# A change to a kernel

A Trainium2 kernel in Tile for eight cores. Each change is traced through the code before it is run; then its result is given, and at the end why.

## The inputs

From the reference program:

~~~python
kernel_name = 'mk_flamingo_gated_d1_seqx_r4_f8da83'
~~~

The reference program's inputs, by name, type and shape, before any split over the cores:

~~~text
x: bfloat16 [64, 128, 256]
ctx_1024: bfloat16 [64, 128, 256]
g_xattn: bfloat16 [1]
g_ffn: bfloat16 [1]
L0_ffn_w_router: bfloat16 [256, 16]
L0_ffn_b_router: bfloat16 [16]
L0_ffn_w1: bfloat16 [1024, 256]
L0_ffn_b1: bfloat16 [1024]
L0_ffn_w2: bfloat16 [256, 1024]
L0_ffn_b2: bfloat16 [256]
~~~

## The kernel

This version passes the check below.

~~~python
import numpy as np
from concourse import bass, mybir
from concourse.libnrt import get_dma_mask_from_physical, logical_to_physical_core_id, PhysicalAddress
BF = mybir.dt.bfloat16
F32 = mybir.dt.float32
ALU = mybir.AluOpType
AF = mybir.ActivationFunctionType
ENG = mybir.EngineType
NB, S, D, H, NH, NE = 8, 128, 256, 1024, 16, 16
NC = 8
BIG = -1.0e30
def input_shard_spec():
    sh = (("core_a", "core_b", "hbm"), None, None)
    return {"x": sh, "ctx_1024": sh}
def _consts(nc):
    import ml_dtypes
    ident = np.eye(128, dtype=np.float32)
    p = np.arange(128)
    par = np.stack([(p // 16) % 2 == 0, (p // 16) % 2 == 1], axis=1).astype(np.float32)
    ind = np.zeros((16, H), np.float32)
    for e in range(NE):
        ind[e, 64 * e:64 * (e + 1)] = 1.0
    return (
        nc.inline_tensor(ident.astype(ml_dtypes.bfloat16), "ident_c"),
        nc.inline_tensor(par, "par_c"),
        nc.inline_tensor(ind.astype(ml_dtypes.bfloat16), "ind_c"),
    )
def kernel(tc, ins, outs):
    nc = tc.nc
    out = outs[0]
    x_d, c_d = ins["x"], ins["ctx_1024"]
    ident_d, par_d, ind_d = _consts(nc)
    with (
        tc.sbuf_pool(name="const", bufs=1) as cp,
        tc.sbuf_pool(name="work", bufs=3) as wp,
        tc.sbuf_pool(name="pt", bufs=3) as ptp,
        tc.psum_pool(name="ps", bufs=2) as sp,
        tc.psum_pool(name="pm", bufs=4) as mp,
    ):
        ident = cp.tile([128, 128], BF, name="ident")
        par = cp.tile([128, 2], F32, name="par")
        ind = cp.tile([128, H], BF, name="ind")
        mks = [cp.tile([128, 128], BF, name=f"mk{i}") for i in range(3)]
        xt = [cp.tile([128, 2, D], BF, name=f"x{i}") for i in range(4)]
        vt = [cp.tile([128, 2, D + 16], BF, name=f"v{i}") for i in range(4)]
        w1n = cp.tile([128, 8, D], BF, name="w1n")
        w2n = cp.tile([128, 2, H], BF, name="w2n")
        wr = cp.tile([128, 2, NE], BF, name="wr")
        br = cp.tile([128, NE], BF, name="br")
        b2 = cp.tile([128, D], BF, name="b2")
        g = cp.tile([128, 2], BF, name="g")
        xv = x_d[:, :, :].rearrange("b s d -> s b d")
        cv = c_d[:, :, :].rearrange("b s d -> s b d")
        nc.gpsimd.memset(ind[:], 0.0)
        nc.sync.dma_start(out=xt[0][:, 0, :], in_=xv[:, 0, :])
        nc.sync.dma_start(out=ident[:], in_=ident_d[:, :])
        nc.sync.dma_start(out=vt[0][:, :, 0:D], in_=cv[:, 0:2, :])
        nc.sync.dma_start(out=par[:], in_=par_d[:, :])
        nc.sync.dma_start(out=xt[0][:, 1, :], in_=xv[:, 1, :])
        nc.sync.dma_start(out=w1n[:], in_=ins["L0_ffn_w1"][:, :].rearrange("(c p) d -> p c d", p=128))
        nc.sync.dma_start(out=xt[1][:], in_=xv[:, 2:4, :])
        nc.sync.dma_start(out=vt[1][:, :, 0:D], in_=cv[:, 2:4, :])
        nc.sync.dma_start(out=g[:, 0:1], in_=ins["g_xattn"][:].unsqueeze(0).to_broadcast([128, 1]))
        nc.sync.dma_start(out=g[:, 1:2], in_=ins["g_ffn"][:].unsqueeze(0).to_broadcast([128, 1]))
        nc.sync.dma_start(out=wr[:], in_=ins["L0_ffn_w_router"][:, :].rearrange("(c p) e -> p c e", p=128))
        nc.sync.dma_start(out=w2n[:], in_=ins["L0_ffn_w2"][:, :].rearrange("(c p) h -> p c h", p=128))
        nc.sync.dma_start(out=xt[2][:], in_=xv[:, 4:6, :])
        nc.sync.dma_start(out=br[:], in_=ins["L0_ffn_b_router"][:].unsqueeze(0).to_broadcast([128, NE]))
        nc.sync.dma_start(out=b2[:], in_=ins["L0_ffn_b2"][:].unsqueeze(0).to_broadcast([128, D]))
        nc.sync.dma_start(out=ind[1:17, :], in_=ind_d[:, :])
        nc.sync.dma_start(out=ind[0:1, :], in_=ins["L0_ffn_b1"][:].unsqueeze(0))
        nc.sync.dma_start(out=vt[2][:, :, 0:D], in_=cv[:, 4:6, :])
        nc.sync.dma_start(out=xt[3][:], in_=xv[:, 6:8, :])
        nc.sync.dma_start(out=vt[3][:, :, 0:D], in_=cv[:, 6:8, :])
        tg = cp.tile([128, 2], F32, name="tg")
        eps = cp.tile([128, 1], F32, name="eps")
        ones = cp.tile([128, 128], BF, name="ones")
        wrf = cp.tile([128, 2, NE], F32, name="wrf")
        wrh = cp.tile([128, 2, 2, NE], BF, name="wrh")
        w1T = cp.tile([128, 2, H], BF, name="w1T")
        w2T = cp.tile([128, 8, D], BF, name="w2T")
        recv = cp.tile([128, NC, NB, D], BF, name="recv")
        yo = [cp.tile([128, D], BF, name=f"yo{b}") for b in range(NB)]
        mv1 = [cp.tile([128, 2, 2], F32, name=f"mv1_{i}") for i in range(4)]
        nm1 = [cp.tile([128, 2], F32, name=f"nm1_{i}") for i in range(4)]
        rs1 = [cp.tile([128, 2], F32, name=f"rs1_{i}") for i in range(4)]
        xh = [cp.tile([128, D], BF, name=f"xh{b}") for b in range(NB)]
        def mtile(name):
            return mp.tile([128, 512], F32, name=name, tag="m")
        def mtile_bf(name):
            return mp.tile([128, 1024], BF, name=name, tag="m")
        def X(b):
            return xt[b // 2][:, b % 2, :]
        def V(b):
            return vt[b // 2][:, b % 2, :]
        st = {}
        def ln1_stats_v(i, js=(0, 1)):
            for j in js:
                s6 = wp.tile([128, 6], F32, name="s6")
                nc.vector.bn_stats(s6[:], xt[i][:, j, :])
                nc.vector.bn_aggr(mv1[i][:, j, :], s6[:])
            w = slice(js[0], js[-1] + 1)
            nc.vector.tensor_scalar(nm1[i][:, w], mv1[i][:, w, 0], -1.0, None, ALU.mult)
        def ln1_stats_a(i, js=(0, 1)):
            w = slice(js[0], js[-1] + 1)
            nc.scalar.activation(rs1[i][:, w], mv1[i][:, w, 1], AF.Ln, bias=eps[:])
            nc.scalar.activation(rs1[i][:, w], rs1[i][:, w], AF.Exp, scale=-0.5)
        def ln1_stats(i, js=(0, 1)):
            ln1_stats_v(i, js)
            ln1_stats_a(i, js)
        def mvn(v):
            if ("mvn", v) not in st:
                st["mvn", v] = wp.tile([128, 2, 2], F32, name="mvn")
            return st["mvn", v]
        def ln1_next(b):
            s6 = wp.tile([128, 6], F32, name="s6")
            nc.vector.bn_stats(s6[:], X(b))
            yield
            mv = mvn(b - 4)
            nc.vector.bn_aggr(mv[:, 1, :], s6[:])
            yield
            nm = wp.tile([128, 1], F32, name="nmn")
            nc.vector.tensor_scalar(nm[:], mv[:, 1, 0:1], -1.0, None, ALU.mult)
            st["nm", b] = nm
            yield
        def ln1_apply(b, eng):
            i, j = b // 2, b % 2
            if b >= 4:
                eng.tensor_scalar(xh[b][:], X(b), st.pop(("nm", b))[:], st.pop(("rs", b))[:], ALU.add, ALU.mult)
                return
            eng.tensor_scalar(xh[b][:], X(b), nm1[i][:, j:j + 1], rs1[i][:, j:j + 1], ALU.add, ALU.mult)
        def T_pe(b):
            p = mtile_bf("tq")
            for c in range(2):
                nc.tensor.transpose(p[:, 128 * c:128 * c + 128], xh[b][:, 128 * c:128 * c + 128], ident[:])
            for c in range(2):
                nc.tensor.transpose(p[:, 256 + 128 * c:384 + 128 * c], V(b)[:, 128 * c:128 * c + 128], ident[:])
            st["tq", b] = p
        def T_ev(b):
            p = st.pop(("tq", b))
            kT = wp.tile([128, 2, 128], BF, name="kT")
            qT = wp.tile([128, 2, 2, 128], BF, name="qT")
            pq = p[:, 0:256].rearrange("p (c q) -> p c q", c=2)
            nc.vector.tensor_scalar(qT[:, :, 0, :], pq, par[:, 0:1], None, ALU.mult)
            yield
            nc.vector.tensor_scalar(qT[:, :, 1, :], pq, par[:, 1:2], None, ALU.mult)
            yield
            nc.vector.tensor_copy(kT[:], p[:, 256:512].rearrange("p (c q) -> p c q", c=2))
            st["qk", b] = (qT, kT)
            yield
        def S_pe(b):
            qT, kT = st.pop(("qk", b))
            ss = [sp.tile([128, 8, 128], F32, name="s") for _ in range(2)]
            for c in range(2):
                for t in range(2):
                    for g2 in range(2):
                        r = 32 * (2 * t + g2)
                        nc.tensor.matmul(
                            ss[t][:, 4 * g2 + 2 * c:4 * g2 + 2 * c + 2, :],
                            lhsT=kT[r:r + 32, c, :], rhs=qT[r:r + 32, c, :, :],
                            start=True, stop=True, tile_position=(r, 0))
            for t in range(2):
                st["s", b, t] = ss[t]
        def S_exp(b, t):
            P = ptp.tile([128, 8, 128], BF, name=f"P{t}")
            nc.scalar.activation(P[:], st.pop(("s", b, t))[:], AF.Exp, scale=0.25)
            st["P", b, t] = P
        def S_mask(b, t):
            P = st["P", b, t]
            nc.gpsimd.affine_select(out=P[:], in_=P[:], pattern=[[0, 8], [1, 128]], compare_op=ALU.is_ge,
                                    fill=0.0, base=0, channel_multiplier=-1)
        def PV_pe(b, t):
            if t == 0:
                st["o", b] = mtile("o")
            o = st["o", b]
            P = st.pop(("P", b, t))
            for i in range(8):
                g2, c, eo = (i >> 2) & 1, (i >> 1) & 1, i & 1
                h = 8 * c + 2 * (2 * t + g2) + eo
                rhs = V(b)[:, 16 * h:D + 16].rearrange("p (n d) -> p n d", d=16)[:, ::(16 - h), :]
                nc.tensor.matmul(o[:, 32 * h:32 * h + 32], lhsT=P[:, i, :], rhs=rhs, start=True, stop=True)
        def PV_ev(b):
            o = st.pop(("o", b))
            ov = o[:].rearrange("p (h n d) -> p h n d", h=16, n=2)
            a = wp.tile([128, D], BF, name="a")
            rd = wp.tile([128, 16, 1], F32, name="rd")
            nc.vector.reciprocal(rd[:], ov[:, :, 1, 0:1])
            yield
            nc.vector.scalar_tensor_tensor(a[:].rearrange("p (h d) -> p h d", h=16), ov[:, :, 0, :], tg[:, 0:1],
                                           rd[:].to_broadcast([128, 16, 16]), ALU.mult, ALU.mult)
            yield
            x1 = wp.tile([128, D], BF, name="x1")
            nc.vector.tensor_tensor(x1[:], a[:], X(b), ALU.add)
            st["x1", b] = [x1]
            yield
            s6 = wp.tile([128, 6], F32, name="s6f")
            mv = mvn(b)
            nc.vector.bn_stats(s6[:], x1[:])
            yield
            nc.vector.bn_aggr(mv[:, 0, :], s6[:])
            st["x1", b] += [mv]
            yield
            x1b = wp.tile([128, D], BF, name="x1b")
            nc.vector.tensor_tensor(x1b[:], x1[:], b2[:], ALU.add)
            st["x1b", b] = x1b
            yield
        def PV_rs(b):
            mv = st["x1", b][1]
            n = 2 if b + 4 < NB else 1
            lnv = wp.tile([128, 2], F32, name="lnv")
            rr = wp.tile([128, 2], F32, name="rr")
            r2g = wp.tile([128, 1], F32, name="r2g")
            mk = mks[b % 3]
            nc.scalar.activation(lnv[:, 0:n], mv[:, 0:n, 1], AF.Ln, bias=eps[:])
            nc.scalar.activation(rr[:, 0:n], lnv[:, 0:n], AF.Exp, scale=-0.5)
            nc.scalar.activation(mk[:, 0:1], lnv[:, 0:1], AF.Exp, scale=0.5)
            nc.scalar.activation(mk[:, 32:33], mv[:, 0, 0:1], AF.Copy)
            nc.scalar.activation(r2g[:], rr[:, 0:1], AF.Copy, scale=tg[:, 1:2])
            r2 = rr[:, 0:1]
            if n == 2:
                st["rs", b + 4] = rr[:, 1:2]
            st["x1", b] += [r2, mk, r2g]
        def X_pe(b):
            x1 = st["x1", b][0]
            p = mtile_bf("tx")
            for c in range(2):
                nc.tensor.transpose(p[:, 128 * c:128 * c + 128], x1[:, 128 * c:128 * c + 128], ident[:])
            st["tx", b] = p
        def X_ev(b):
            xT = wp.tile([128, 2, 128], BF, name="xT")
            nc.vector.tensor_copy(xT[:], st.pop(("tx", b))[:, 0:256].rearrange("p (c q) -> p c q", c=2))
            st["xT", b] = xT
        def R_pe(b):
            xT = st["xT", b]
            lp = mtile("lp")
            for c in range(2):
                for l in range(2):
                    nc.tensor.matmul(lp[:, 0:16], lhsT=xT[:, c, :], rhs=wrh[:, l, c, :], start=(c + l == 0),
                                     stop=(c + l == 2))
            st["lp", b] = lp
        def R_ev(b):
            _, _, r2, mk, _ = st["x1", b]
            lg = wp.tile([128, 16], F32, name="lg")
            nc.vector.scalar_tensor_tensor(lg[:], st.pop(("lp", b))[:, 0:16], r2, br[:], ALU.mult, ALU.add)
            yield
            m8 = wp.tile([128, 8], F32, name="m8")
            nc.vector.max(m8[:], lg[:])
            yield
            nc.vector.tensor_scalar(mk[:, 1:17], lg[:], m8[:, 3:4], BIG, ALU.is_lt, ALU.mult)
            yield
        def M_pe(b):
            p = mtile_bf("mT")
            nc.tensor.transpose(p[:, 0:128], st["x1", b][3][:], ident[:])
            st["mT", b] = p
        def M_ev(b):
            mT = wp.tile([128, 128], BF, name="mTs")
            nc.vector.tensor_copy(mT[:], st.pop(("mT", b))[:, 0:128])
            st["mTs", b] = mT
        def F1_pe(b, half):
            xT, mT = st["xT", b], st["mTs", b]
            hp = mtile("hp")
            for jj in range(4):
                j = 4 * half + jj
                for c in range(2):
                    nc.tensor.matmul(hp[:, 128 * jj:128 * jj + 128], lhsT=w1T[:, c, 128 * j:128 * j + 128],
                                     rhs=xT[:, c, :], start=(c == 0), stop=False)
                nc.tensor.matmul(hp[:, 128 * jj:128 * jj + 128], lhsT=ind[:, 128 * j:128 * j + 128], rhs=mT[:],
                                 start=False, stop=True)
            st["hp", b, half] = hp
        def F1_ev(b, half):
            hT = wp.tile([128, 4, 128], BF, name=f"hT{half}")
            nc.scalar.activation(hT[:], st.pop(("hp", b, half))[:].rearrange("p (j q) -> p j q", j=4), AF.Relu)
            st["hT", b, half] = hT
        def F2_pe(b, half):
            if half == 0:
                st["y", b] = mtile("y")
            hT = st.pop(("hT", b, half))
            for jj in range(4):
                j = 4 * half + jj
                nc.tensor.matmul(st["y", b][:, 0:256], lhsT=hT[:, jj, :], rhs=w2T[:, j, :], start=(j == 0), stop=(j == 7))
        def F2_ev(b):
            _, _, _, _, r2g = st.pop(("x1", b))
            nc.vector.scalar_tensor_tensor(yo[b][:], st.pop(("y", b))[:, 0:256], r2g[:], st.pop(("x1b", b))[:], ALU.mult, ALU.add)
        def W1(c):
            p = mtile_bf("tw")
            for j in range(8):
                nc.tensor.transpose(p[:, 128 * j:128 * j + 128], w1n[:, j, 128 * c:128 * c + 128], ident[:])
            nc.vector.tensor_copy(w1T[:, c, :], p[:])
        def W2(j2):
            p = mtile_bf("tw")
            for jj in range(4):
                j = 4 * j2 + jj
                for c in range(2):
                    nc.tensor.transpose(p[:, 256 * jj + 128 * c:256 * jj + 128 * c + 128],
                                        w2n[:, c, 128 * j:128 * j + 128], ident[:])
            nc.scalar.copy(w2T[:, 4 * j2:4 * j2 + 4, :], p[:].rearrange("p (j d) -> p j d", j=4))
        def WS():
            for k in range(2):
                p = mtile("ws")
                for c in range(2):
                    nc.tensor.matmul(p[:], lhsT=ones[:], rhs=w1T[:, c, 512 * k:512 * k + 512], start=(c == 0),
                                     stop=(c == 1))
                nc.scalar.activation(ind[32:33, 512 * k:512 * k + 512], p[32:33, :], AF.Copy, scale=-256.0)
        def WR():
            p = mtile("wc")
            for c in range(2):
                nc.tensor.matmul(p[:, 0:16], lhsT=ones[:], rhs=wr[:, c, :], start=(c == 0), stop=(c == 1))
            for c in range(2):
                nc.vector.tensor_tensor(wrf[:, c, :], wr[:, c, :], p[:, 0:16], ALU.subtract)
            nc.vector.tensor_copy(wrh[:, 0, :, :], wrf[:])
            nc.vector.tensor_tensor(wrh[:, 1, :, :], wrf[:], wrh[:, 0, :, :], ALU.subtract)
        def gates():
            nc.vector.tensor_scalar(tg[:], tg[:], 1.0, None, ALU.add)
            nc.vector.reciprocal(tg[:], tg[:])
            nc.vector.tensor_scalar(tg[:], tg[:], -2.0, 1.0, ALU.mult, ALU.add)
            nc.vector.tensor_scalar(b2[:], b2[:], tg[:, 1:2], None, ALU.mult)
        ovw = out[:, :, :].rearrange("(r b) s d -> s r b d", r=NC)
        phys = [logical_to_physical_core_id(n) for n in range(128)]
        def send(b):
            for arm in tc.SwitchCoreId([ENG.Pool, ENG.SP], n=128):
                r = arm.logical % 8
                root = phys[arm.logical - r]
                if r:
                    pa = PhysicalAddress.from_phys(root)
                    cc.remote_dma(recv[:, r, b, :], yo[b][:], remote_sem=cc.sems[b], pid=pa.pnc,
                                  routing_id=pa.rid, dma_engine_mask=get_dma_mask_from_physical(int(arm), root))
                else:
                    if b == 0:
                        cc.wait_entry_barrier(synchronizes=[])
                    nc.sync.dma_start(out=ovw[:, 0, b, :], in_=yo[b][:])
                    inc = sum(bin(get_dma_mask_from_physical(phys[arm.logical + q], root)).count("1")
                              for q in range(1, 8))
                    cc.wait_inc(cc.sems[b], inc, acquire=[recv[:, 1:8, b, :]])
                    nc.sync.dma_start(out=ovw[:, 1:8, b, :], in_=recv[:, 1:8, b, :])
        with tc.collective(replica_groups=[list(range(8))], shared_outs=[recv[:]], sems=NB) as cc:
            with tc.manual_schedule(engines={ENG.PE, ENG.Activation, ENG.DVE, ENG.Pool}):
                nc.vector.memset(eps[:], 1e-5)
                for m in mks:
                    nc.gpsimd.memset(m[:], 0.0)
                nc.vector.memset(ones[:], 1.0 / 256)
                nc.scalar.preload_act_table_set("natural_log_exp_and_others")
                for i in range(4):
                    nc.gpsimd.memset(vt[i][:, :, D:D + 16], 1.0)
                def go(g, n=9):
                    for _ in range(n):
                        if next(g, 1):
                            break
                ln1_stats(0, (0,))
                ln1_apply(0, nc.vector)
                T_pe(0)
                go(T_ev(0))
                S_pe(0)
                S_exp(0, 0)
                S_mask(0, 0)
                ln1_stats(0, (1,))
                ln1_stats_v(1)
                W1(0)
                ln1_apply(1, nc.vector)
                S_exp(0, 1)
                S_mask(0, 1)
                T_pe(1)
                go(T_ev(1))
                ln1_stats_a(1)
                ln1_apply(2, nc.gpsimd)
                nc.scalar.activation(tg[:], g[:], AF.Exp, scale=2.0)
                gates()
                W1(1)
                S_pe(1)
                S_exp(1, 0)
                S_mask(1, 0)
                S_exp(1, 1)
                ln1_apply(3, nc.gpsimd)
                S_mask(1, 1)
                WR()
                go(ln1_next(4))
                PV_pe(0, 0)
                PV_pe(0, 1)
                T_pe(2)
                pv = PV_ev(0)
                te = T_ev(2)
                go(pv, 2)
                go(te, 1)
                go(pv, 1)
                W2(0)
                X_pe(0)
                go(te, 1)
                go(pv, 1)
                X_ev(0)
                go(te, 1)
                go(pv, 1)
                PV_rs(0)
                R_pe(0)
                re = R_ev(0)
                S_pe(2)
                S_exp(2, 0)
                S_mask(2, 0)
                S_exp(2, 1)
                go(ln1_next(5))
                go(re, 1)
                T_pe(3)
                te = T_ev(3)
                W2(1)
                go(te, 1)
                go(re, 1)
                go(te, 1)
                go(re, 1)
                go(te, 1)
                go(pv)
                WS()
                M_pe(0)
                M_ev(0)
                for v in range(1, NB + 1):
                    hv, hs, ht = v < NB, v + 2 < NB, v + 3 < NB
                    pv = te = re = iter(())
                    if hv:
                        PV_pe(v, 0)
                        PV_pe(v, 1)
                        pv = PV_ev(v)
                    go(pv, 3)
                    F1_pe(v - 1, 0)
                    F1_ev(v - 1, 0)
                    if v + 3 < NB:
                        ln1_apply(v + 3, nc.gpsimd)
                    if v + 1 < NB:
                        S_mask(v + 1, 1)
                    if v >= 2:
                        send(v - 2)
                    if hs:
                        S_pe(v + 2)
                    if hv:
                        X_pe(v)
                        go(pv, 2)
                        X_ev(v)
                        PV_rs(v)
                    if v + 5 < NB:
                        go(ln1_next(v + 5))
                    F1_pe(v - 1, 1)
                    F1_ev(v - 1, 1)
                    if hv:
                        R_pe(v)
                        re = R_ev(v)
                    if hs:
                        S_exp(v + 2, 0)
                        S_mask(v + 2, 0)
                        S_exp(v + 2, 1)
                    if ht:
                        T_pe(v + 3)
                        te = T_ev(v + 3)
                    go(re, 1)
                    go(te, 1)
                    go(re, 1)
                    go(te, 1)
                    go(re, 1)
                    go(te, 1)
                    go(pv)
                    F2_pe(v - 1, 0)
                    F2_pe(v - 1, 1)
                    if hv:
                        M_pe(v)
                        M_ev(v)
                    F2_ev(v - 1)
                send(NB - 1)
~~~

## The check

Each version is built for the chip and then run in the instruction-level simulator with its race detector on. The run must end, and the outputs must be finite and agree with the reference within bounds. A version can fail by a data race, a semaphore race, a deadlock, NaN or inf, wrong values, a read of memory that it has not written, or a refusal by the build. The simulator fills memory that was never written with NaN and refuses most reads of bytes that still belong to an earlier tile. Tile gives a tile its slot at its first write; tiles of one tag take their slots in the order in which the code first writes them, while other ready work may be reordered; a deadlock over slots is found when the kernel is built.

## Change 1, to the kernel above

~~~diff
--- before.py
+++ after.py
@@ -35,7 +35,7 @@
         tc.sbuf_pool(name="work", bufs=3) as wp,
         tc.sbuf_pool(name="pt", bufs=3) as ptp,
         tc.psum_pool(name="ps", bufs=2) as sp,
-        tc.psum_pool(name="pm", bufs=4) as mp,
+        tc.psum_pool(name="pm", bufs=1) as mp,
     ):
         ident = cp.tile([128, 128], BF, name="ident")
         par = cp.tile([128, 2], F32, name="par")
@@ -85,10 +85,11 @@
         nm1 = [cp.tile([128, 2], F32, name=f"nm1_{i}") for i in range(4)]
         rs1 = [cp.tile([128, 2], F32, name=f"rs1_{i}") for i in range(4)]
         xh = [cp.tile([128, D], BF, name=f"xh{b}") for b in range(NB)]
-        def mtile(name):
-            return mp.tile([128, 512], F32, name=name, tag="m")
-        def mtile_bf(name):
-            return mp.tile([128, 1024], BF, name=name, tag="m")
+        bank = {"o": "a", "tx": "a", "lp": "a", "mT": "a", "hp0": "b", "tq": "b", "hp1": "c", "y": "d"}
+        def mtile(name, tag=None):
+            return mp.tile([128, 512], F32, name=name, tag=tag or bank[name])
+        def mtile_bf(name, tag=None):
+            return mp.tile([128, 1024], BF, name=name, tag=tag or bank[name])
         def X(b):
             return xt[b // 2][:, b % 2, :]
         def V(b):
@@ -213,13 +214,15 @@
             mk = mks[b % 3]
             nc.scalar.activation(lnv[:, 0:n], mv[:, 0:n, 1], AF.Ln, bias=eps[:])
             nc.scalar.activation(rr[:, 0:n], lnv[:, 0:n], AF.Exp, scale=-0.5)
-            nc.scalar.activation(mk[:, 0:1], lnv[:, 0:1], AF.Exp, scale=0.5)
-            nc.scalar.activation(mk[:, 32:33], mv[:, 0, 0:1], AF.Copy)
-            nc.scalar.activation(r2g[:], rr[:, 0:1], AF.Copy, scale=tg[:, 1:2])
             r2 = rr[:, 0:1]
             if n == 2:
                 st["rs", b + 4] = rr[:, 1:2]
             st["x1", b] += [r2, mk, r2g]
+            yield
+            nc.scalar.activation(mk[:, 0:1], lnv[:, 0:1], AF.Exp, scale=0.5)
+            nc.scalar.activation(mk[:, 32:33], mv[:, 0, 0:1], AF.Copy)
+            nc.scalar.activation(r2g[:], rr[:, 0:1], AF.Copy, scale=tg[:, 1:2])
+            yield
         def X_pe(b):
             x1 = st["x1", b][0]
             p = mtile_bf("tx")
@@ -258,7 +261,7 @@
             st["mTs", b] = mT
         def F1_pe(b, half):
             xT, mT = st["xT", b], st["mTs", b]
-            hp = mtile("hp")
+            hp = mtile(f"hp{half}")
             for jj in range(4):
                 j = 4 * half + jj
                 for c in range(2):
@@ -282,12 +285,12 @@
             _, _, _, _, r2g = st.pop(("x1", b))
             nc.vector.scalar_tensor_tensor(yo[b][:], st.pop(("y", b))[:, 0:256], r2g[:], st.pop(("x1b", b))[:], ALU.mult, ALU.add)
         def W1(c):
-            p = mtile_bf("tw")
+            p = mtile_bf("tw", "cd"[c])
             for j in range(8):
                 nc.tensor.transpose(p[:, 128 * j:128 * j + 128], w1n[:, j, 128 * c:128 * c + 128], ident[:])
             nc.vector.tensor_copy(w1T[:, c, :], p[:])
         def W2(j2):
-            p = mtile_bf("tw")
+            p = mtile_bf("tw", "cd"[j2])
             for jj in range(4):
                 j = 4 * j2 + jj
                 for c in range(2):
@@ -296,13 +299,13 @@
             nc.scalar.copy(w2T[:, 4 * j2:4 * j2 + 4, :], p[:].rearrange("p (j d) -> p j d", j=4))
         def WS():
             for k in range(2):
-                p = mtile("ws")
+                p = mtile("ws", "cd"[k])
                 for c in range(2):
                     nc.tensor.matmul(p[:], lhsT=ones[:], rhs=w1T[:, c, 512 * k:512 * k + 512], start=(c == 0),
                                      stop=(c == 1))
                 nc.scalar.activation(ind[32:33, 512 * k:512 * k + 512], p[32:33, :], AF.Copy, scale=-256.0)
         def WR():
-            p = mtile("wc")
+            p = mtile("wc", "a")
             for c in range(2):
                 nc.tensor.matmul(p[:, 0:16], lhsT=ones[:], rhs=wr[:, c, :], start=(c == 0), stop=(c == 1))
             for c in range(2):
@@ -347,59 +350,57 @@
                             break
                 ln1_stats(0, (0,))
                 ln1_apply(0, nc.vector)
+                ln1_stats(0, (1,))
                 T_pe(0)
                 go(T_ev(0))
+                ln1_apply(1, nc.vector)
                 S_pe(0)
                 S_exp(0, 0)
                 S_mask(0, 0)
-                ln1_stats(0, (1,))
-                ln1_stats_v(1)
-                W1(0)
-                ln1_apply(1, nc.vector)
                 S_exp(0, 1)
                 S_mask(0, 1)
                 T_pe(1)
+                ln1_stats_v(1)
                 go(T_ev(1))
                 ln1_stats_a(1)
                 ln1_apply(2, nc.gpsimd)
+                W1(0)
+                S_pe(1)
                 nc.scalar.activation(tg[:], g[:], AF.Exp, scale=2.0)
-                gates()
-                W1(1)
-                S_pe(1)
                 S_exp(1, 0)
                 S_mask(1, 0)
                 S_exp(1, 1)
                 ln1_apply(3, nc.gpsimd)
                 S_mask(1, 1)
-                WR()
-                go(ln1_next(4))
+                gates()
+                W1(1)
                 PV_pe(0, 0)
                 PV_pe(0, 1)
+                pv = PV_ev(0)
+                go(pv, 3)
                 T_pe(2)
-                pv = PV_ev(0)
                 te = T_ev(2)
-                go(pv, 2)
-                go(te, 1)
-                go(pv, 1)
+                WR()
                 W2(0)
                 X_pe(0)
                 go(te, 1)
-                go(pv, 1)
                 X_ev(0)
-                go(te, 1)
-                go(pv, 1)
-                PV_rs(0)
+                go(te)
+                S_pe(2)
+                go(ln1_next(4))
+                go(pv, 2)
+                rs = PV_rs(0)
+                go(rs, 1)
                 R_pe(0)
                 re = R_ev(0)
-                S_pe(2)
                 S_exp(2, 0)
                 S_mask(2, 0)
-                S_exp(2, 1)
-                go(ln1_next(5))
                 go(re, 1)
                 T_pe(3)
                 te = T_ev(3)
                 W2(1)
+                go(rs, 1)
+                S_exp(2, 1)
                 go(te, 1)
                 go(re, 1)
                 go(te, 1)
@@ -407,11 +408,12 @@
                 go(te, 1)
                 go(pv)
                 WS()
+                go(ln1_next(5))
                 M_pe(0)
                 M_ev(0)
                 for v in range(1, NB + 1):
                     hv, hs, ht = v < NB, v + 2 < NB, v + 3 < NB
-                    pv = te = re = iter(())
+                    pv = te = re = rs = iter(())
                     if hv:
                         PV_pe(v, 0)
                         PV_pe(v, 1)
@@ -423,19 +425,21 @@
                         ln1_apply(v + 3, nc.gpsimd)
                     if v + 1 < NB:
                         S_mask(v + 1, 1)
-                    if v >= 2:
-                        send(v - 2)
+                    if v >= 3:
+                        send(v - 3)
                     if hs:
                         S_pe(v + 2)
                     if hv:
                         X_pe(v)
                         go(pv, 2)
                         X_ev(v)
-                        PV_rs(v)
-                    if v + 5 < NB:
-                        go(ln1_next(v + 5))
+                        rs = PV_rs(v)
+                        go(rs, 1)
+                    if v >= 2:
+                        F2_ev(v - 2)
                     F1_pe(v - 1, 1)
                     F1_ev(v - 1, 1)
+                    go(rs, 1)
                     if hv:
                         R_pe(v)
                         re = R_ev(v)
@@ -458,5 +462,8 @@
                     if hv:
                         M_pe(v)
                         M_ev(v)
-                    F2_ev(v - 1)
+                    if v + 5 < NB:
+                        go(ln1_next(v + 5))
+                F2_ev(NB - 1)
+                send(NB - 2)
                 send(NB - 1)
~~~

### Trace

1. The diff, in order.
   - `pm` goes from `bufs=4` with one tag `"m"` to `bufs=1` with tags a, b, c, d.
   - `bank` maps o, tx, lp, mT to a; hp0, tq to b; hp1 to c; y to d.
   - `PV_rs` becomes a generator. `lnv`, `rr` and the appends come first; `mk` columns 0 and 32 and `r2g` come after a `yield`.
   - `F1_pe` names its tile `hp0` or `hp1`.
   - `W1`, `W2` and `WS` take tags c then d; `WR` takes a.
   - The prologue is reordered (`ln1_stats(0,(1,))`, `W1`, `gates`, `WR`, `ln1_next`, `S_exp(2,1)`).
   - In the loop, `send(v - 3)` replaces `send(v - 2)`, `F2_ev(v - 2)` moves to mid-trip, `ln1_next(v + 5)` moves to the trip's end, and `F2_ev(NB - 1)` and `send(NB - 2)` are added to the tail.

2. PSUM space. Each `pm` tile is 512*4 = 1024*2 = 2048 bytes, one bank. Four tags times one buffer is 4 banks. `sp` holds two tiles of 8*128*4 = 4096 bytes, 4 banks. The sum is 8 of 8, as before. The names without an explicit tag (o, tx, lp, mT, hp0, hp1, tq, y) are all keys of `bank`; tw, ws and wc pass a tag. No KeyError arises.

3. Does single buffering make PE wait for a reader that stands behind it? The four compute engines keep the written order, so a cycle needs a tile whose last reader is written after the next first write in its tag. Prologue:
   - Tag b: tq0, read by `go(T_ev(0))`, then tq1, read by `go(T_ev(1))`, then tq2, whose three reads are the `go(te, 1)` and `go(te)` around `X_ev(0)`. tq3 comes after all of them and is drained by three `go(te, 1)`.
   - Tag a: o0. Its readers are the reciprocal and the scalar_tensor_tensor, the first two steps of `go(pv, 3)`. Then wc, read by the subtracts inside `WR`; tx0, read by `X_ev(0)`; lp0, read by the first `go(re, 1)`; mT0, read by `M_ev(0)`. Every reader precedes the next tile.
   - Tag c: W1(0) with its copy, W2(0) with its ScalarE copy, ws k=0 with its activation. Tag d: W1(1), W2(1), ws k=1, likewise.
   No backward edge in the prologue.

4. Loop, v=1.
   - Tag a: o1 after `M_ev(0)`; `go(pv, 3)` drains it; tx1, then `X_ev(1)`; lp1, drained by the first `go(re, 1)`; mT1, then `M_ev(1)`.
   - Tag b: hp0 of block 0 follows the three reads of tq3 and is read by `F1_ev(0, 0)`; tq4 comes later in the trip and is drained by three `go(te, 1)`.
   - Tag c: hp1 of block 0 follows ws k=0 and is read by `F1_ev(0, 1)`.
   - Tag d: y0 is started in `F2_pe(0, 0)` and not read in this trip.
   v=2: `F2_ev(0)` is written before `F2_pe(1, 0)` starts y1. That is the tight place: one bank for y and the reader moved into the next trip. In DVE order `F2_ev(0)` needs only y0, already written, `r2g` and `x1b`, so nothing it needs lies behind it.
   v=5: tq is no longer made (`ht` false), and hp0 follows the hp0 already read by `F1_ev(3, 0)`.
   v=8: `hv` is false; `F2_ev(6)` frees y6 before `F2_pe(7, 0)`, and the tail's `F2_ev(7)` reads y7. The order is acyclic.

5. Accumulation bits. The Trainium skill's PSUM page states that a `first_mm` matmul clears the bits of the whole bank over the quadrants it writes, so a foreign start amid an open group would lose its sum. y is open between `F2_pe(b, 0)` and `F2_pe(b, 1)`, which are adjacent, and it owns bank d. In hp, the three matmuls of one `jj` finish before the next `start`. lp is one group of four. No other tile writes a live bank, since each tag has a single slot.

6. `PV_rs` as a generator: does any consumer see a missing entry? `mv = st["x1", b][1]` runs at the first `go(rs, 1)`. `PV_ev` appends `mv` in its fifth step; in both places three steps then two precede. The list is then `[x1, mv, r2, mk, r2g]`, five entries, as `R_ev` and `F2_ev` unpack. The second `go(rs, 1)` precedes `M_pe` in both places, so `mk` column 0, column 32 and `r2g` are written before the transpose and before `F2_ev`. `R_ev` writes columns 1 to 16, disjoint. In the prologue the second half follows `W2(1)`, still before `M_pe(0)`. At v=8 `rs = iter(())`, and `next(g, 1)` breaks.

7. `work` tiles under the later `F2_ev`, with three slots.
   - `x1b(b)` is written late in trip b and read in the middle of trip b+2; `x1b(b+3)` comes in trip b+3. At most b and b+1 are live at that read, so three slots suffice.
   - `r2g(b)` is written in trip b and read in b+2; its slot is next wanted in trip b+3.
   - `rr(b)` holds `rs` for b+4, read by `ln1_apply` in trip b+1.
   - `lnv` is last read in the same trip.
   - `yo[b]` has a tile per block.
   No slot cycle.

8. `ln1_next` moved to the end of the trip. `PV_rs(b)` with n=2 reads `mv[:, 0:2, 1]`, so row 1 must exist first. For b=0, `go(ln1_next(4))` comes before `PV_rs(0)`. For b=1, `go(ln1_next(5))` comes before the loop. For b=2 and 3, blocks 6 and 7 are done at the end of trips 1 and 2. For b=4, n=1. `ln1_apply(4)` to `ln1_apply(7)` at v=1 to 4 find `nm` made before the loop or in trips 1 and 2, and `rs` from `PV_rs(v - 1)`. `mvn(3)`, at the end of trip 2, takes the slot of `mvn(0)`, whose last reader is the prologue's column 32 copy. `nmn` for block 7 reuses block 4's, read at v=1.

9. Score tiles. `S_pe(2)` needs both `sp` slots: `S_exp(1, 0)` and `S_exp(1, 1)` are earlier. `S_pe(3)`, in trip 1, follows `S_exp(2, 1)`, written after `W2(1)`. `S_mask(2, 1)` runs in trip 1 and `PV_pe(2)` in trip 2. `S_mask(1, 1)` is in the prologue, before `PV_pe(1)`. `S_pe(1)` follows `go(T_ev(1))`, which makes its `qT` and `kT`.

10. Moved reads in the prologue. `ln1_apply(1)` follows `ln1_stats(0, (1,))`. `T_pe(2)` uses `xh[2]` from GpSimd, which needs `nm1[1]` and `rs1[1]`, both earlier. `gates()` follows the Exp that writes `tg` and precedes the first use in `PV_ev(0)`; the scaled `b2` precedes the `x1b` step. `WR` precedes `R_pe(0)`. `WS` needs both halves of `w1T`, written by `W1(0)` and `W1(1)`, and fills `ind[32:33]` before `F1_pe(0, 0)`. No new operand or engine pairing appears.

11. Sends. Trips 3 to 8 send 0 to 5; the tail sends 6 and 7. Each semaphore `cc.sems[b]` is still used once per sender, with the same `inc`, and the entry barrier stays with b=0, still the first send. `yo[v-3]` is written by `F2_ev(v-3)` in trip v-1; `yo[6]` in trip 8; `yo[7]` just before. A root waiting in `send(b)` needs the other cores' send b, which waits for nothing from the root's later work. The insides of `tc.collective` are left out, but the sequence of calls to it is unchanged.

12. Weighing. No fault was found. The riskiest access is the delayed `F2_ev` with a single y bank; it closes because `F2_ev(v - 2)` stands before `F2_pe(v - 1, 0)` in each trip. Next is tag a, shared by five kinds of tile, where every reader precedes the following writer. The arithmetic is unchanged. The forecast is a pass.

Verdict before the run: it passes the check (chance of passing: 91 in 100).

### Result

The version passed the check.

## Why change 1 passed

A near version failed with a data race:

~~~text
concourse.bass_interp.WorkerRaceCondition: Worker process crashed during simulation: 1 (exit code 1)
Worker 1 raised bass_rust.RaceCondition: Multi-core race on recv_157: prior op issued by core 4, current op issued by core 4 (detected on core 0)
WRITE(recv_157) without proper synchronization with prior op WRITE(recv_157) that updates collective_5_88 to 8, but this WRITE only waited on collective_5_88 >= 0.
[cut]
~~~

From that version to this one:

~~~diff
--- before.py
+++ after.py
@@ -465,5 +465,4 @@
                     if v + 5 < NB:
                         go(ln1_next(v + 5))
-                send(NB - 3)
                 F2_ev(NB - 1)
                 send(NB - 2)
~~~

In the trip with v = 8 the passing version already runs `send(v - 3)`, which is `send(5)`, and the tail adds `send(NB - 2)` and `send(NB - 1)`, blocks 6 and 7. So each of the eight blocks is sent once. `send(b)` on a non-root core writes the root's slice `recv[:, r, b, :]` and raises `cc.sems[b]`, and nothing in it makes a sender wait for an earlier write of that slice. The passing version is free of this race because each slice gets only one remote write.

The near version kept `send(NB - 3)` after the loop. That is `send(5)` again, since NB - 3 = 5. Core 4 then issues two writes to `recv[:, 4, 5, :]` on the root, with no wait between them. The message fits: both ops were issued by core 4, detected on core 0, both WRITE on `recv_157`; the first "updates collective_5_88 to 8", and the second "only waited on collective_5_88 >= 0". The 5 in that semaphore's name likely is slot 5, the block sent twice; the message does not name the block. The DMA page of the Trainium skill says two DMAs are not ordered by sharing an engine or queue, and only a completion wait orders them. Removing the line leaves one write per slice.

On a chip. No chip run of this version is shown, and a pass in the simulator leaves that open.

The trace in hindsight. The forecast was right. Step 11 decided it: "Trips 3 to 8 send 0 to 5; the tail sends 6 and 7" is the count that the near version breaks, and recounting gives eight sends for eight blocks. Its words "the sequence of calls to it is unchanged" hold as well: the order of the sends is the same, though each of `send(0)` to `send(5)` comes one trip later and `send(6)` moves to the tail. Step 4 is false where it says that at v=5 "hp0 follows the hp0 already read by `F1_ev(3, 0)`": the tile before it in tag b is tq7, made by `T_pe(7)` in trip 4 after `F1_ev(3, 0)`, and hp0 follows hp0 only from v=6. The three `go(te, 1)` of trip 4 read tq7 before `F1_pe(4, 0)`, so the order is still acyclic. Step 12 named the single y bank as the riskiest access; the run settles that doubt, but the near failure lay in the sends. Step 11 said that the insides of `tc.collective` were left out.

To carry over. When a software-pipelined loop's send is delayed by a trip, list every block index sent by the loop's trips and by the tail, and check that each appears exactly once, because a second unwaited remote write to the same slice is a race.
